# A change to a kernel

A Trainium2 kernel in raw Bass. Each change is traced through the code before it is run; then its result is given, and at the end why.

## The inputs

From the reference program:

~~~python
kernel_name = 'mk_decoder_postln_d1_seqx_r8_5a9664'
~~~

The reference program's inputs, by name, type and shape:

~~~text
x: float32 [64, 64, 128]
ctx_1024: float32 [64, 64, 128]
L0_attn_mask: bool [4, 256]
L0_attn_W_qk: float32 [128, 1024]
L0_attn_W_v: float32 [128, 128]
L0_attn_W_out: float32 [128, 128]
L0_attn_b_out: float32 [128]
L0_attn_conv: float32 [8, 21]
L0_xattn_w_igate: float32 [4, 384]
L0_xattn_b_igate: float32 [4]
L0_xattn_w_fgate: float32 [4, 384]
L0_xattn_b_fgate: float32 [4]
L0_xattn_ln_weight: float32 [128]
L0_ffn_shared_up: float32 [1, 128, 512]
L0_ffn_shared_down: float32 [1, 512, 128]
L0_ffn_routed_up: float32 [8, 128, 512]
L0_ffn_routed_down: float32 [8, 512, 128]
L0_ffn_router_w: float32 [128, 8]
~~~

## The kernel

This version passes the check below. Parts that the changes do not touch are left out, as marked.

~~~python
import concourse.bass as bass
from concourse import mybir
from contextlib import ExitStack
F32 = mybir.dt.float32
F32R = mybir.dt.float32r
BF16 = mybir.dt.bfloat16
I32 = mybir.dt.int32
ALU = mybir.AluOpType
ACT = mybir.ActivationFunctionType
AX = mybir.AxisListType
P = 128
B, S, D = 64, 64, 128
NT = B * S // P
GT = 4
NG = NT // GT
W = GT * P
H, DQ = 8, 64
# ... lines 18 to 47 left out
    def start(self, base):
        self.base, self.n = base, 0
# ... lines 50 to 52 left out
def spread(ap, shape):
    return ap.unsqueeze(len(shape) - 1).broadcast_to(shape)
def decoder_layer(nc, x, ctx_in, w_qk, w_v, w_out, b_out, conv, w_ig, b_ig, w_fg, b_fg, ln_w,
                  sh_up, sh_down, ro_up, ro_down, router_w, out):
    es = ExitStack()
    def sb(name, shape, dt=F32):
        return es.enter_context(nc.sbuf_tensor(name, shape, dt))
    def sem(name):
        return es.enter_context(nc.semaphore(name))
    pair = es.enter_context(nc.psum_tensor("pair", [P, 2, 512], F32))
    bank = [pair[:, n, :] for n in range(2)]
    bank += [es.enter_context(nc.psum_tensor(f"bank{n}", [P, 512], F32)) for n in range(2, 8)]
    x_tok = x.rearrange("(t a) s d -> (a s) t d", a=2)
    ctx_tok = ctx_in.rearrange("(t a) s d -> (a s) t d", a=2)
    out_tok = out.rearrange("(t a) s d -> (a s) t d", a=2)
    conv_pad = nc.dram_tensor("conv_pad", (H, P), F32, kind="Internal").ap()
    slots = nc.dram_tensor("slots", (E * REG + FILL_TILES * P, ROW), F32, kind="Internal").ap()
    routed = nc.dram_tensor("routed", (2 * B * S + DUMP * P, D), F32, kind="Internal").ap()
    tkr = sb("tkr", [P, NT, ROW])
    tok = tkr[:, :, 0:D]
    x2T = sb("x2T", [P, NT * P])
    total_in = sb("total_in", [P, NT, D])
    wup = sb("wup", [P, E * FF])
    wdn = sb("wdn", [P, E * FC * D])
    sup = sb("sup", [P, FF])
    sdn = sb("sdn", [P, FC, D])
    ident = sb("ident", [P, P])
    onesb = sb("onesb", [P, P], BF16)
    trib = sb("trib", [P, P], BF16)
    eps = sb("eps", [P, 1])
    bout = sb("bout", [P, D])
    wv = sb("wv", [P, D])
    wo = sb("wo", [P, D])
    wq_hi = sb("wq_hi", [P, H, D], F32R)
    wq_lo = sb("wq_lo", [P, H, D], F32R)
    xT_hi = [sb(f"xT_hi{n}", [P, W], F32R) for n in range(2)]
    xT_lo = [sb(f"xT_lo{n}", [P, W], F32R) for n in range(2)]
    cpad = sb("cpad", [H, P])
    cin = sb("cin", [H, 2 * MAXPOS + 1])
    bias = sb("bias", [P, H, S])
    gw = sb("gw", [2 * NH, 3 * D])
    gwT = sb("gwT", [P, 3, 2 * NH])
    HR = P // GT
    wg = [sb(f"wg{n}", [P, 2, HR]) for n in range(2)]
    bi = sb("bi", [P, 1])
    bf = sb("bf", [P, 1])
    lnw = sb("lnw", [P, D])
    rw = sb("rw", [P, E])
    flip = sb("flip", [S, P])
    xT = sb("xT", [P, W])
    zbuf = sb("zbuf", [P, max(H * W, NT * ROW)])
    z = [a[:, 0:H * W].rearrange("p (h w) -> p h w", h=H) for a in (zbuf, wup)]
    tk1 = zbuf[:, 0:NT * ROW].rearrange("p (t r) -> p t r", r=ROW)
    prob = sb("prob", [P, GT, H * S])
    wqk = prob[:, 0:2, :].rearrange("p a b -> p (a b)")
    wqk_cut = wqk.rearrange("p (w e c d) -> p w c e d", w=2, e=2, c=H // 2)
    wq_cut = [w[:, :, :].rearrange("p (w c) (e d) -> p w c e d", w=2, e=2) for w in (wq_hi, wq_lo)]
    negmax = sb("negmax", [P, GT, H])
# ... lines 111 to 117 stand in the diff
    mv = sb("mv", [P, GT, 2])
    lnv = sb("lnv", [P, GT])
    rstd = sb("rstd", [P, GT])
    cs = sb("cs", [P, GT, D])
    x1T = sb("x1T", [P, W])
    hankel = probT[0:S, :].rearrange("p (h s) -> p h s", h=H)
    xTp = [xT, x1T]
    cT = [sb(f"cT{n}", [P, W]) for n in range(2)]
    qblk = [sb(f"qblk{n}", [P, 2 * GT, NH, S]) for n in range(2)]
    vals = [sb(f"vals{n}", [P, GT, NH, DH + 1]) for n in range(2)]
    fpre = sb("fpre", [P, P])
    flog = sb("flog", [P, P])
    logf = sb("logf", [P, P])
    cumf = sb("cumf", [P, P])
    arow = sb("arow", [P, P])
    amax = sb("amax", [P, P])
    emx = sb("emx", [P, P])
    mrow = sb("mrow", [P, P])
    keep_s = sb("keep_s", [P, 2, S])
    drop_s = sb("drop_s", [P, 2, S])
    al = [sb(f"al{n}", [P, GT, 2, S]) for n in range(2)]
    onlymask = sb("onlymask", [P, 1])
    emul = sb("emul", [P, 1])
    rh = [sb(f"rh{n}", [P, 2, NH, S]) for n in range(2)]
    row = sb("row", [P, 2 * NH])
    a_add = sb("a_add", [P, 1])
    cen = sb("cen", [P, P])
    neps = sb("neps", [P, 1])
    decay = sb("decay", [P, 2, NH * S])
    cmat = sb("cmat", [P, 2, NH * S])
    floor = [sb(f"floor{n}", [P, GT, NH]) for n in range(2)]
    nrm = sb("nrm", [P, GT, NH])
    hst = [sb(f"hst{n}", [P, GT * NH, DH]) for n in range(2)]
    nsq = sb("nsq", [P, GT * NH])
    hsq = sb("hsq", [P, GT * NH, DH])
    hlw = sb("hlw", [P, GT * NH, DH])
    hva = sb("hva", [P, GT * NH])
    hln = sb("hln", [P, GT * NH])
    hrs = sb("hrs", [P, GT * NH])
    mvf = sb("mvf", [P, NT, 2])
    lnf = sb("lnf", [P, NT])
    rstdf = sb("rstdf", [P, NT])
    shift = sb("shift", [P, NT])
    lg = sb("lg", [P, RT, E])
    m8 = sb("m8", [P, RT])
    cand = sb("cand", [P, RT, E])
    hot = sb("hot", [P, 2, RT, E])
    hotb = sb("hotb", [P, RT, E], BF16)
    psum_e = sb("psum_e", [P, RT])
    p2nd = sb("p2nd", [P, RT])
    io_e = sb("io_e", [P, E])
    io_128 = sb("io_128", [1, NT])
    io_full = sb("io_full", [1, NT // 2])
    io_tau = sb("io_tau", [1, ALONE])
    io_reg = sb("io_reg", [1, E])
    cum = sb("cum", [1, NR + 1, E])
    one_row = sb("one_row", [1, P])
    sel = sb("sel", [P, 2, RT, E])
    slot = sb("slot", [P, 2, NT], I32)
    one8 = sb("one8", [1, E])
    cnt = sb("cnt", [1, E])
    padi = sb("padi", [1, E], I32)
    gt = sb("gt", [1, E, NT])
    ntile = sb("ntile", [1, E])
    ctile = sb("ctile", [1, E])
    skip = sb("skip", [1, E])
    capf = sb("capf", [1, E + 1])
    used = sb("used", [1, E + 1])
    more = sb("more", [1, E])
    tau0 = sb("tau0", [1, ALONE])
    tcmp = sb("tcmp", [1, ALONE, E])
    texp = sb("texp", [1, ALONE])
    texpi = sb("texpi", [1, ENTRIES], I32)
    toff = sb("toff", [1, ALONE])
    toffi = sb("toffi", [1, ENTRIES], I32)
    prefill = x2T[:, 0:DUMP * ROW].rearrange("p (b r) -> p b r", r=ROW)
    shT = [qblk[a][:, :, :, :].rearrange("p n h s -> p (n h s)").rearrange("p (c w) -> p c w", w=W) for a in range(2)]
    NX = 2 * NP
    xr = [zbuf[:, n * ROW:(n + 1) * ROW] for n in range(NX)]
    yr = [rh[0][:, :, :, :].rearrange("p a h s -> p (a h s)")[:, n * D:(n + 1) * D] for n in range(4)]
    xrT = cT[0][:, 0:2 * P].rearrange("p (a d) -> p a d", a=2)
    wst = [a[:, :, :].rearrange("p a b -> p (a b)") for a in (decay, cmat)]
    wst_hi, wst_lo = ([w[:, 4 * q:4 * q + 4, :].rearrange("p a b -> p (a b)") for q in range(2)] for w in (wq_hi, wq_lo))
    xp_hi, xp_lo = ([w[1][:, q * 2 * P:(q + 1) * 2 * P] for q in range(2)] for w in (xT_hi, xT_lo))
    x2_hi, x2_lo = ([w[:, 4 * n:4 * n + 4, :].rearrange("p a b -> p (a b)") for n in range(2)] for w in (wq_hi, wq_lo))
    sup_hi, sup_lo = xT_hi[0], xT_lo[0]
    hT = prob[:, 2:4, :]
    hTp = prob[:, :, :].rearrange("p (q b) (c a d) -> p q b c a d", q=2, c=2, a=2)
# ... lines 206 to 212 stand in the diff
    rstd1_ok x2_ok bsteps x2T_ps lg_ps lg_ok lmax_ok lexp_ok tokb_ok lnd_ok fl_ps hlw_ok
    tk_ok x2e_ok shift_ok rsteps hotb_ok rank_ps cum_ok slot_ok cnt_ok toff_ok st_pad iota_ok
    pre_ok mask_ok shu_ps sh_ok shd_ps shk_ps base_ok xr_ps xrT_ok up_ps wst_ok hT_ok y_ps y_ok passed_pool
    passed_dve passed_act passed_pe mv2_ok lnv2_ok rstd2_ok fina_ok find_ok tot_ps st_fin st_out""".split()
    s = {n: sem(n) for n in names}
    ld_xr = [sem(f"ld_xr{n}") for n in range(NP)]
    sc_y = [sem(f"sc_y{n}") for n in range(4)]
    ld_y = [sem(f"ld_y{n}") for n in range(NG)]
    scat = [sem(f"scat{n}") for n in range(NR)]
    def g4(t):
        return bass.ds(t, GT)
    SH_BANK = [0, 1, 7, 3]
    FIN_BANK = [4, 5, 0, 1, 2, 3, 6, 7]
    A_TILES = [(3, g + 1) for g in range(NG - 3)] + [(4, NG - 2), (0, NG - 2), (4, NG - 1)]
    D_TILES = [(1, g + 1) for g in range(NG - 3)] + [(0, NG - 3), (4, NG - 2), (0, NG - 2)]
    def total(t):
        g, k = t // GT, t % GT
        return bank[FIN_BANK[g]][:, k * D:(k + 1) * D]
    def x_bank(g):
        return bank[4 if g == 0 else 0]
    def places(r):
        return bank[5 if r < NR - 2 else 6][:, 264:264 + (RT + 1) * E]
    def c_bank(g):
        return bank[5 if g == 0 else 1]
    block = es.enter_context(nc.Block())
    @block.sync
    def _(sp):
        def load_x(g):
            r = slice(g * GT, g * GT + GT)
            if g > 1:
                sp.wait_ge(s["ld_tok"], 16 * (g - 1))
            sp.dma_start(tok[:, r, :], x_tok[:, r, :]).then_inc(s["ld_tok1" if g == 1 else "ld_tok"], 16)
        sp.dma_start(cin[:, :], conv).then_inc(s["ld_conv"], 16)
        load_x(0)
        sp.dma_start(wqk, w_qk).then_inc(s["ld_wqk"], 16)
        load_x(1)
        sp.dma_start(gw[0:NH, :], w_ig).then_inc(s["ld_gw"], 16)
        sp.dma_start(gw[NH:2 * NH, :], w_fg).then_inc(s["ld_gw"], 16)
        for dst, src in ((bi[:, :], bass.AP(tensor=b_ig.tensor, offset=0, ap=[[0, P // NH], [1, NH], [1, 1]])),
                         (bf[:, :], bass.AP(tensor=b_fg.tensor, offset=0, ap=[[0, P // NH], [1, NH], [1, 1]])),
                         (rw[:, :], router_w),
                         (lnw[:, :], bass.AP(tensor=ln_w.tensor, offset=0, ap=[[0, P], [1, D]]))):
            sp.dma_start(dst, src).then_inc(s["ld_small"], 16)
        sp.wait_ge(s["cpad_ok"], 3)
        sp.dma_start(conv_pad, cpad[:, :]).then_inc(s["st_cpad"], 16)
        sp.wait_ge(s["st_cpad"], 16)
        sp.dma_start(hankel, bass.AP(tensor=conv_pad.tensor, offset=0, ap=[[1, S], [P, H], [1, S]])).then_inc(s["ld_hank"], 16)
        for g in range(2, NG):
            load_x(g)
        sp.wait_ge(s["pre_ok"], 1)
        for n in range(FILL_TILES // DUMP):
            rows = slice(E * REG + n * DUMP * P, E * REG + (n + 1) * DUMP * P)
            if n > 0:
                sp.wait_ge(s["pr_ps"], 2 * n)
            sp.dma_start(slots[rows, :].rearrange("(b p) r -> p b r", p=P), prefill[:, :, :]).then_inc(s["st_out"], 16)
        sp.dma_start(sup[:, :], sh_up[0]).then_inc(s["ld_sh"], 16)
        sp.dma_start(sdn[:, :, :], sh_down[0].rearrange("(c p) h -> p c h", p=P)).then_inc(s["ld_sh"], 16)
        sp.dma_start(wdn[:, :].rearrange("p (e c h) -> p e c h", e=E, c=FC),
# ... lines 271 to 342 left out
    def _(pool):
        st = Steps(pool, s["const_p"])
        def x_lo(g, q):
            pool.wait_ge(s["xhi_ok"], g + 1)
            if not isinstance(g, int) or g >= 2:
                pool.wait_ge(s["z_ps"], H * (g - 1))
# ... lines 349 to 357 left out
        st(pool.affine_select(out=ident[:, :], in_=ident[:, :], compare_op=ALU.not_equal, fill=1.0,
                              base=0, pattern=[[-1, P]], channel_multiplier=1))
        st(pool.memset(flip[:, :], 0.0))
        st(pool.affine_select(out=flip[:, :].rearrange("p (a s) -> p a s", a=2), in_=flip[:, :].rearrange("p (a s) -> p a s", a=2),
                              compare_op=ALU.not_equal, fill=1.0, base=1 - S, pattern=[[0, 2], [1, S]], channel_multiplier=1))
        st(pool.memset(trib[:, :], 1.0))
        st(pool.affine_select(out=trib[:, :], in_=trib[:, :], compare_op=ALU.is_gt, fill=0.0, base=0,
                              pattern=[[1, P]], channel_multiplier=-1))
# ... lines 366 to 396 left out
        for a in range(2):
            mst(pool.tensor_scalar(drop_s[:, a, :].rearrange("p (i r) -> p i r", i=GT), key, BIG, None, ALU.mult))
# ... lines 399 to 407 left out
        mst(pool.tensor_scalar(onlymask[:, :], onlymask[:, :], -2.0 * BIG, None, ALU.mult))
        mst(pool.tensor_tensor(bi[:, :], bi[:, :], onlymask[:, :], ALU.add))
        def weighted(g):
# ... lines 411 to 413 left out
            pool.tensor_tensor(hlw[:, :, :].rearrange("p (k h) d -> p k (h d)", k=GT),
                               hst[g % 2][:, :, :].rearrange("p (k h) d -> p k (h d)", k=GT),
                               lnw[:, :].unsqueeze(1).broadcast_to([P, GT, D]), ALU.mult).then_inc(s["hlw_ok"], 1)
# ... lines 417 to 484 left out
        pool.wait_ge(s["s_ps"], NT)
# ... lines 486 to 488 left out
        pool.wait_ge(s["mask_ok"], N_MASK)
        for h in range(NH // 2, NH):
            pool.tensor_scalar(rh[0][:, :, h, :], amax[:, :].rearrange("p (a s) -> p a s", a=2),
                               row[:, NH + h:NH + h + 1], row[:, h:h + 1], ALU.mult, ALU.add).then_inc(s["rh_ok"], 1)
        for g in range(1, 5):
            weighted(g - 1)
        in_sixth()
        in_seventh()
        in_last()
        weighted(NG - 1)
        first = IN_B
        pool.wait_ge(s["shu_ps"], FC + 2)
        scatter(first)
        pool.wait_ge(s["x2T_ps"], NG - 1)
        scatter(first + 1)
        pool.wait_ge(s["shu_ps"], FC + FC)
        scatter(first + 2)
        pool.wait_ge(s["shk_ps"], 2)
        scatter(first + 3)
        pool.wait_ge(s["shd_ps"], 1)
        scatter(first + 4)
        pool.wait_ge(s["lg_ps"], NG - 1)
        scatter(first + 5)
        for g in range(2, NG):
            in_shared(g)
        pool.wait_ge(s["shk_ps"], 3 * (NG - 1) + 2)
        scatter(IN_LOOP - 2)
        pool.wait_ge(s["shd_ps"], NG)
        scatter(IN_LOOP - 1)
        def rows_out(t, n):
            pause(pool, s["y_ok"], t + 1, s["passed_pool"])
            pool.indirect_dma_start(routed, bass.IndirectOffsetOnAxis(ap=xr[n][:, :].bitcast(I32)[:, DEST:DEST + 1], axis=0),
                                    yr[n % 4][:, :], None).then_inc(sc_y[n % 4], 16)
        for t in range(2 * NX):
            rows_out(t, t % NX)
            if t % 2 == 0 and IN_LOOP + t // 2 < 2 * NT:
                scatter(IN_LOOP + t // 2)
        with pool.Fori(2, SLOT_TILES // NX) as i:
            for n in range(NX):
                rows_out(NX * i + n, n)
        for n in range(SLOT_TILES % NX):
            rows_out(SLOT_TILES - SLOT_TILES % NX + n, n)
    @block.scalar
    def _(act):
        def x_hi(g, q):
            act.wait_ge(s["xT_ok"], g + 1)
            if not isinstance(g, int) or g >= 2:
                act.wait_ge(s["z_ps"], H * (g - 1))
            act.activation(xT_hi[q][:, :], xTp[q][:, :], ACT.Copy).then_inc(s["xhi_ok"], 1)
        def x_evac(g, q):
            act.wait_ge(s["xT_ps"], g + 1)
            act.activation(xTp[q][:, :], bank[7][:, :], ACT.Copy).then_inc(s["xT_ok"], 1)
        def z_evac(g, h, q):
            act.wait_ge(s["z_ps"], H * g + h + 1)
            act.activation(z[q][:, h, :], bank[4 + h % 2][:, :], ACT.Copy).then_inc(s["z_ok"], 1)
        def exps(g, k):
            act.wait_ge(s["logit_ok"], GT * g + k + 1)
            act.activation(prob[:, k, :], prob[:, k, :], ACT.Exp).then_inc(s["exp_ok"], 1)
# ... lines 547 to 552 stand in the diff
            act.wait_ge(ln_sem, count)
            act.activation(r_out, ln_out, ACT.Exp, scale=-0.5).then_inc(r_sem, 1)
        def v_evac(g, first):
            act.wait_ge(s["v_ps"], g + 1)
            if not first:
                act.wait_ge(s["av_ps"], GT * g)
            for half in range(2):
                r = slice(half * S, half * S + S)
                act.activation(vblk[r, :, half, :], bank[7][r, :].rearrange("p (n d) -> p n d", d=DV),
                               ACT.Copy).then_inc(s["v_ok"], 1)
        def turned_x(g):
            act.wait_ge(s["x1T_ps"], g + 1)
            act.activation(xTp[g % 2][:, :], x_bank(g)[:, :], ACT.Copy).then_inc(s["x1T_ok"], 1)
        def turned_ctx(g):
            act.wait_ge(s["cT_ps"], g + 1)
            act.activation(cT[g % 2][:, :], c_bank(g)[:, :], ACT.Copy).then_inc(s["cT_ok"], 1)
        def queries(g, h):
            r = slice(h * DH, (h + 1) * DH)
            act.activation(qblk[g % 2][r, :, h, :], x_bank(g)[r, :].rearrange("p (n s) -> p n s", s=S),
                           ACT.Copy).then_inc(s["qblk_ok"], 1)
        def values(g):
            act.wait_ge(s["vc_ps"], g + 1)
            act.activation(vals[g % 2][:, :, :, 0:DH], c_bank(g)[:, :].rearrange("p (k h d) -> p k h d", k=GT, h=NH),
                           ACT.Copy).then_inc(s["vals_ok"], 1)
        def gates(g):
            act.wait_ge(s["g_ps"], g + 1)
            act.activation(flog[:, :], bank[7][:, 0:P], ACT.Abs, bias=bf[:, 0:1]).then_inc(s["fabs_ok"], 1)
            act.activation(fpre[:, :], bank[7][:, 0:P], ACT.Identity, bias=bf[:, 0:1])
            act.wait_ge(s["fabs_ok"], g + 1)
            act.activation(flog[:, :], flog[:, :], ACT.Exp, scale=-1.0).then_inc(s["fexp_ok"], 1)
            act.wait_ge(s["fexp_ok"], g + 1)
            act.activation(flog[:, :], flog[:, :], ACT.Ln, bias=1.0).then_inc(s["flog_ok"], 1)
        def maxima(g):
            act.wait_ge(s["mrow_ok"], g + 1)
            act.wait_ge(s["mask_ok"], N_MASK)
            act.activation(emx[:, :], mrow[:, :], ACT.Exp, scale=emul[:, 0:1]).then_inc(s["emx_ok"], 1)
            for h in range(NH if g > 0 else NH // 2):
                act.activation(rh[g % 2][:, :, h, :], amax[:, :].rearrange("p (a s) -> p a s", a=2), ACT.Identity,
# ... lines 591 to 596 stand in the diff
                turned_x(0)
            if more:
                z_evac(g + 1, 0, 1 - q)
# ... lines 600 to 605 stand in the diff
                z_evac(g + 1, 3, 1 - q)
# ... lines 607 to 612 stand in the diff
            if front:
                act.wait_ge(s["qzero_ok"], 2)
                for h in range(NH):
                    queries(0, h)
            if more:
                z_evac(g + 1, 4, 1 - q)
                z_evac(g + 1, 5, 1 - q)
            exps(g, 2)
            if turn:
                x_evac(g + 2, q)
# ... lines 623 to 628 stand in the diff
                z_evac(g + 1, 7, 1 - q)
            exps(g, 3)
        def rsqrt_a(g):
            rsqrt(s["mv_ok"], GT * g + GT, mv[:, :, 1], lnv[:, :], s["lnv_ok"], rstd[:, :], s["rstd_ok"], g + 1)
        act.preload_act_table_set("natural_log_exp_and_others")
        act.dma_start(wv[:, :], w_v).then_inc(s["ld_attn"], 16)
        act.dma_start(wo[:, :], w_out).then_inc(s["ld_attn"], 16)
        act.dma_start(bout[:, :], bass.AP(tensor=b_out.tensor, offset=0, ap=[[0, P], [1, D]])).then_inc(s["ld_attn"], 16)
        act.wait_ge(s["xT_ps"], 1)
        act.activation(xT_hi[0][:, :], bank[7][:, :], ACT.Copy).then_inc(s["xhi_ok"], 1)
        act.wait_ge(s["ld_wqk"], 16)
        for w in range(2):
            for e in range(2):
                act.activation(wq_cut[0][:, w, :, e, :], wqk_cut[:, w, :, e, :], ACT.Copy,
                               scale=DQ ** -0.5 if w == 0 else 1.0).then_inc(s["wq_ok"], 1)
        act.wait_ge(s["xlo_ok"], 1)
        x_evac(0, 0)
        for h in range(4):
            z_evac(0, h, 0)
        x_evac(1, 1)
        x_hi(1, 1)
        for h in range(4, H):
            z_evac(0, h, 0)
        act.wait_ge(s["const_v"], 1)
        group_a(0, 0, True, first=True)
        with act.Fori(0, (NG - 4) // 2) as i:
            for n in range(2):
                group_a(2 * i + 1 + n, 1 - n, True)
# ... lines 657 to 664 stand in the diff
            act.wait_ge(s["x2T_ps"], g + 1)
            act.activation(x2T[:, g * W:(g + 1) * W], bank[2][:, :], ACT.Copy).then_inc(s["x2e_ok"], 1)
        def probabilities(r):
            act.wait_ge(s["lmax_ok"], r + 1)
            act.activation(lg[:, :, :], lg[:, :, :], ACT.Exp).then_inc(s["lexp_ok"], 1)
        def floors(g):
            act.wait_ge(s["fl_ps"], g + 1)
            act.activation(floor[g % 2][:, :, :], bank[7][:, 2 * P:3 * P].rearrange("p (k r) -> p k r", k=GT)[:, :, 0:NH],
                           ACT.Copy).then_inc(s["floor_ok"], 1)
        def decays(g, k):
            act.wait_ge(s["dd_ps"], GT * g + k + 1)
            act.activation(decay[:, k % 2, :], bank[3 + k % 2][:, 256:512], ACT.Exp).then_inc(s["decay_ok"], 1)
        def heads_of(j):
            return bank[5 + j][:, 0:264].rearrange("p (n d) -> p n d", d=DH + 1)[:, :, 0:DH]
        def heads_keep(g):
            act.wait_ge(s["nrm_ok"], g + 1)
            if g >= 2:
                act.wait_ge(s["hlw_ok"], g - 1)
            for j in range(2):
                act.activation(hst[g % 2][:, 8 * j:8 * j + 8, :], heads_of(j), ACT.Copy).then_inc(s["h_ok"], 1)
        def squares(g):
            for j in range(2):
                act.activation(hsq[:, 8 * j:8 * j + 8, :], heads_of(j), ACT.Square).then_inc(s["hsq_ok"], 1)
            act.activation(nsq[:, :], nrm[:, :, :].rearrange("p k h -> p (k h)"), ACT.Square, scale=LN_EPS ** 0.5,
                           bias=neps[:, 0:1]).then_inc(s["nsq_ok"], 1)
        def rsqrt_h(g):
            act.wait_ge(s["hva_ok"], g + 1)
            act.activation(hln[:, :], hva[:, :], ACT.Ln).then_inc(s["hln_ok"], 1)
            act.wait_ge(s["hln_ok"], g + 1)
            act.activation(hrs[:, :], hln[:, :], ACT.Exp, scale=-0.5).then_inc(s["hrs_ok"], 1)
        def rsqrt_x(g):
            rsqrt(s["mv1_ok"], GT * g + GT, mv[:, :, 1], lnv[:, :], s["lnv1_ok"], rstd[:, :], s["rstd1_ok"], g + 1)
        def group_b(g):
            now, before, last = 0 <= g < NG, 0 <= g - 1 < NG, 0 <= g - 2 < NG
            after, second = 0 <= g + 1 < NG, 0 <= g + 2 < NG
            if now:
                floors(g)
            if before:
                heads_keep(g - 1)
            if g >= 4 and g % 2 == 0:
                probabilities((g - 4) // 2)
            if now:
                decays(g, 0)
            if before:
                squares(g - 1)
            if last:
                rsqrt_x(g - 2)
            if now:
                decays(g, 1)
            if after:
                queries(g + 1, 0)
                queries(g + 1, 1)
                gates(g + 1)
                values(g + 1)
            if before:
                rsqrt_h(g - 1)
            if now:
                decays(g, 2)
# ... lines 723 to 728 left out
            if last:
# ... lines 730 to 818 left out
        def last_rstd(g):
            r = slice(g * GT, g * GT + GT)
            act.wait_ge(s["mv2_ok"], GT * g + GT)
            act.activation(lnf[:, r], mvf[:, r, 1], ACT.Ln, bias=eps[:, 0:1]).then_inc(s["lnv2_ok"], 1)
            act.wait_ge(s["lnv2_ok"], g + 1)
            act.activation(rstdf[:, r], lnf[:, r], ACT.Exp, scale=-0.5).then_inc(s["rstd2_ok"], 1)
        def last_act(g):
            act.wait_ge(s["shift_ok"], min(g + 1, NG - 1))
            for t in range(g * GT, g * GT + A_TILES[g][0]):
                m = act.activation(fin[:, t, :], total(t), ACT.Identity, scale=rstdf[:, t:t + 1], bias=shift[:, t:t + 1])
# ... lines 829 to 836 left out
    def _(pe):
# ... lines 838 to 844 left out
        def x_turn(g):
# ... lines 846 to 850 left out
            if g >= 2:
                pe.wait_ge(s["ld_tok"], 16 * g)
                pe.wait_ge(s["v_ok"], 2 * (g - 1))
# ... lines 854 to 856 left out
        def z_mm(g, h):
# ... lines 858 to 860 left out
            if g > 0 or h >= 2:
                pe.wait_ge(s["z_ok"], H * g + h - 1)
            mm(bank[4 + h % 2][:, :], wq_hi[:, h, :], xh[:, :], start=True, stop=False)
            mm(bank[4 + h % 2][:, :], wq_lo[:, h, :], xh[:, :], start=False, stop=False)
            mm(bank[4 + h % 2][:, :], wq_hi[:, h, :], xl[:, :], start=False, stop=True).then_inc(s["z_ps"], 1)
        def proj(g, k):
            pe.wait_ge(s["oT_ok"], GT * g + k + 1)
            mm(bank[2 + k % 2][:, 264:264 + D], oT[k % 2][:, :], wo[:, :], start=True, stop=True).then_inc(s["pr_ps"], 1)
        def scores(g, k):
            if k == 0:
                pe.wait_ge(s["z_ok"], H * g + H)
# ... lines 872 to 880 left out
            m.then_inc(s["s_ps"], 1)
        def values(g):
# ... lines 883 to 890 left out
            m.then_inc(s["v_ps"], 1)
        def prob_turn(g, k):
            pe.wait_ge(s["exp_ok"], GT * g + k + 1)
            pe.wait_ge(s["pT_ok"], GT * g + k + 1)
            for j in range(4):
                m = pe.transpose(bank[6][:, j * P:(j + 1) * P], prob[:, k, j * P:(j + 1) * P], ident[:, :])
            m.then_inc(s["pT_ps"], 1)
        def heads(g, k):
            pe.wait_ge(s["pT_ok"], GT * g + k + 2)
            pe.wait_ge(s["res_ok"], GT * g + k + 3)
            if k == 0:
                pe.wait_ge(s["v_ok"], 2 * g + 2)
# ... lines 903 to 909 left out
            m.then_inc(s["av_ps"], 1)
        def group_a(g):
            more, first, last = g + 1 < NG, g == 0, g == NG - 1
# ... lines 913 to 917 left out
            if last:
# ... lines 919 to 939 left out
            if last:
# ... lines 941 to 948 left out
            if last:
# ... lines 950 to 953 left out
            if last:
                pe.wait_ge(s["pT_ok"], GT * g + 3)
# ... lines 956 to 960 left out
            if last:
# ... lines 962 to 1002 left out
        for h in range(H):
            if h % 4 == 0:
                pe.wait_ge(s["wqlo_ok"], 2 + h // 2)
# ... lines 1006 to 1099 left out
        def group_b(g):
            now, last = 0 <= g < NG, 0 <= g - 2 < NG
# ... lines 1102 to 1118 left out
            if last:
# ... lines 1120 to 1139 left out
            if last:
# ... lines 1141 to 1270 left out
        first = 2 * MATES
# ... lines 1272 to 1289 left out
    def _(dve):
        tt, tsc, stt = dve.tensor_tensor, dve.tensor_scalar, dve.scalar_tensor_tensor
        dve.sem_inc(s["res_ok"], GT)
        dve.sem_inc(s["pT_ok"], 1)
        st = Steps(dve, s["vsteps"])
        dve.wait_ge(s["ld_conv"], 16)
        lo = S - 1 - MAXPOS
        nn = 2 * MAXPOS + 1
        dve.tensor_copy(cpad[:, lo:lo + nn], cin[:, :]).then_inc(s["cpad_ok"], 1)
        dve.tensor_copy(cpad[:, 0:lo], cin[:, 0:1].broadcast_to([H, lo])).then_inc(s["cpad_ok"], 1)
        dve.tensor_copy(cpad[:, lo + nn:P], cin[:, nn - 1:nn].broadcast_to([H, P - lo - nn])).then_inc(s["cpad_ok"], 1)
        st(dve.memset(eps[:, :], LN_EPS))
        st(dve.memset(onesb[:, :], 1.0))
        st(dve.memset(one8[:, :], 1.0))
        st(dve.memset(vblk[:, :, :, :], 0.0))
        st(dve.memset(dblk[:, :, :], 0.0))
        st(dve.memset(dblk[0:S, 0, :], 1.0))
        st(dve.memset(dblk[S:P, 1, :], 1.0))
        dve.wait_ge(s["xhi_ok"], 1)
        tt(xT_lo[0][:, :], bank[7][:, :], xT_hi[0][:, :], ALU.subtract).then_inc(s["xlo_ok"], 1)
        for w in range(2):
            for e in range(2):
                dve.wait_ge(s["wq_ok"], 2 * w + e + 1)
                stt(wq_cut[1][:, w, :, e, :], wqk_cut[:, w, :, e, :], DQ ** -0.5 if w == 0 else 1.0, wq_cut[0][:, w, :, e, :],
                    ALU.mult, ALU.subtract).then_inc(s["wqlo_ok"], 1)
        for q in range(2):
            st(dve.memset(vals[q][:, :, :, DH:DH + 1], 1.0))
        st(dve.memset(keep_s[:, :, :], 1.0))
        st(dve.memset(keep_s[:, :, 0], 0.0))
        st(dve.memset(neps[:, :], LN_EPS ** 0.5 * 1e-6))
        st(dve.memset(one_row[:, :], 1.0))
        dve.sem_inc(s["const_v"], 1)
        dve.wait_ge(s["ld_small"], 16 * 4)
        st(tsc(lnw[:, :], lnw[:, :], 1.0, None, ALU.add))
        dve.wait_ge(s["gwT_ps"], 1)
        st(dve.tensor_copy(gwT[:, :, :], bank[6][:, 0:24].rearrange("p (a b) -> p a b", a=3)))
        st(tt(gwT[:, 1, :], gwT[:, 1, :], gwT[:, 2, :], ALU.add))
        for n in range(2):
            for ty, cols in ((0, NH), (1, 0)):
                st(dve.tensor_copy(wg[n][:, ty, :].rearrange("p (j h) -> p j h", h=NH),
                                   gwT[:, n, cols:cols + NH].unsqueeze(1).broadcast_to([P, HR // NH, NH])))
        dve.wait_ge(s["const_p"], 2)
        st(dve.tensor_reduce(row[:, :], ident[:, :].rearrange("p (k r) -> p r k", k=GT)[:, 0:2 * NH, :], AX.X, ALU.add))
        st(dve.tensor_reduce(a_add[:, :], row[:, NH:2 * NH], AX.X, ALU.add))
        st(tsc(a_add[:, :], a_add[:, :], -1.0, None, ALU.mult))
        st(dve.tensor_reduce(onlymask[:, :], ident[:, :].rearrange("p (i r) -> p i r", i=GT)[:, :, HR // 2:HR], AX.XY, ALU.add))
        dve.sem_inc(s["gw_ok"], 1)
        dve.wait_ge(s["hank_ps"], 1)
        dve.tensor_copy(bias[:, :, :].rearrange("p h s -> p (h s)"), bank[2][:, :]).then_inc(s["bias_ok"], 1)
        dve.wait_ge(s["bias_ok"], 1)
        def layernorm(g, mv_sem, rstd_sem, src, dst, done):
            dve.wait_ge(rstd_sem, g + 1)
            for k in range(GT):
                tsc(dst[:, k, :], src[:, k, :], mv[:, k, 0:1], rstd[:, k:k + 1],
                    ALU.subtract, ALU.mult).then_inc(done, 1)
        def scores(g, k, st):
            dve.wait_ge(s["s_ps"], GT * g + k + 1)
            p3 = prob[:, k, :].rearrange("p (h j) -> p h j", h=H)
            tt(prob[:, k, :].rearrange("p (e x) -> p e x", e=2), pair[:, :, 0:256],
               bias[:, :, :].rearrange("p (e c) j -> p e (c j)", e=2), ALU.add).then_inc(s["read_ok"], 1)
# ... lines 1350 to 1359 stand in the diff
                dve.wait_ge(s["tokb_ok"], g + 1)
            tt(res[:, k, :], bank[2 + k % 2][:, 264:264 + D], tok[:, g * GT + k, :], ALU.add).then_inc(s["res_ok"], 1)
            dve.wait_ge(s["res_ok"], GT * g + k + 1 + GT)
            dve.bn_stats(stats[:, k, :], res[:, k, :]).then_inc(s["stat_ok"], 1)
# ... lines 1364 to 1370 stand in the diff
        ist = Steps(dve, s["igsteps"])
        I_STEPS = 4
        def front_rows(g):
            ist.start(g * I_STEPS)
            if g == 0:
                dve.wait_ge(s["mask_ok"], N_MASK)
            dve.wait_ge(s["flog_ok"], g + 1)
            ist(stt(logf[:, :], fpre[:, :], 0.0, flog[:, :], ALU.min, ALU.subtract))
            ist(dve.tensor_tensor_scan(cumf[:, :], keep_s[:, :, :].rearrange("p a s -> p (a s)"), logf[:, :], 0.0,
                                       ALU.mult, ALU.add))
            ist(stt(arow[:, :], bank[7][:, P:2 * P], bi[:, 0:1], cumf[:, :], ALU.add, ALU.subtract))
        def front_max(g):
            if g > 0:
                dve.wait_ge(s["rh_ok"], NH * g)
            ist(dve.tensor_tensor_scan(amax[:, :], drop_s[:, :, :].rearrange("p a s -> p (a s)"), arow[:, :], 0.0,
                                       ALU.add, ALU.max))
            tt(mrow[:, :], cumf[:, :], amax[:, :], ALU.add).then_inc(s["mrow_ok"], 1)
            assert ist.n == I_STEPS
        def front_keys(g):
            for k in range(GT):
                r = slice(k * HR, k * HR + NH)
# ... lines 1392 to 1428 stand in the diff
        bst = Steps(dve, s["bsteps"])
        def score(g, k):
            t = GT * g + k
            dve.wait_ge(s["decay_ok"], t + 1)
            if t >= 2:
                dve.wait_ge(s["u_ps"], t - 1)
            stt(cmat[:, k % 2, :], bank[3 + k % 2][:, 0:256], DH ** -0.5, decay[:, k % 2, :],
                ALU.mult, ALU.mult).then_inc(s["c_ok"], 1)
        def normaliser(g):
            dve.wait_ge(s["u_ps"], GT * g + GT)
            dve.wait_ge(s["floor_ok"], g + 1)
            for j in range(2):
                u = bank[5 + j][:, 0:264].rearrange("p (n d) -> p n d", d=DH + 1)
                m = dve.tensor_reduce(nrm[:, 2 * j:2 * j + 2, :].rearrange("p k h -> p (k h)"), u[:, :, DH:DH + 1], AX.X, ALU.max,
                                      apply_absolute_value=True)
                if j == 1:
                    bst(m)
            stt(nrm[:, :, :], floor[g % 2][:, :, :], 1e11, nrm[:, :, :], ALU.min, ALU.max).then_inc(s["nrm_ok"], 1)
        def logits_out(g):
            if g >= 2 and g % 2 == 0:
                dve.wait_ge(s["hotb_ok"], g // 2)
            pause(dve, s["lg_ps"], g + 1, s["passed_dve"])
            dve.tensor_copy(lg[:, (g % 2) * GT:(g % 2) * GT + GT, :], bank[2][:, 0:GT * E].rearrange("p (k e) -> p k e", k=GT)).then_inc(s["lg_ok"], 1)
        def variance(g):
            dve.wait_ge(s["hsq_ok"], 2 * g + 2)
            bst(dve.tensor_reduce(hva[:, :], hsq[:, :, :], AX.X, ALU.add))
            dve.wait_ge(s["nsq_ok"], g + 1)
            stt(hva[:, :], hva[:, :], 1.0 / DH, nsq[:, :], ALU.mult, ALU.add).then_inc(s["hva_ok"], 1)
        def residual_b(g):
            dve.wait_ge(s["hrs_ok"], g + 1)
            dve.wait_ge(s["hlw_ok"], g + 1)
            tt(hlw[:, :, :], hlw[:, :, :], spread(hrs[:, :], [P, GT * NH, DH]), ALU.mult).then_inc(s["hn_ok"], 1)
            dve.wait_ge(s["hn_ok"], g + 1)
            h3 = hlw[:, :, :].rearrange("p (k h) d -> p k (h d)", k=GT)
            tt(res[:, :, :], h3, tok[:, g4(g * GT), :], ALU.add).then_inc(s["res1_ok"], 1)
            dve.wait_ge(s["res1_ok"], g + 1)
        def moments_b(g):
            for k in range(GT):
                m = dve.bn_stats(stats[:, k, :], res[:, k, :])
            m.then_inc(s["lnd_ok"], 1)
            pause(dve, s["lnd_ok"], g + 1, s["passed_dve"])
            for k in range(GT):
                dve.bn_aggr(mv[:, k, :], stats[:, k, :]).then_inc(s["mv1_ok"], 1)
        def x2_out(g):
            layernorm(g, s["mv1_ok"], s["rstd1_ok"], res, tok[:, g * GT:g * GT + GT, :], s["x2_ok"])
        r = Steps(dve, s["rsteps"])
        full = [P, RT, E]
        first_expert = io_e[:, :].unsqueeze(1).broadcast_to(full)
        def route_logits(b):
            dve.wait_ge(s["lg_ok"], 2 * b + 2)
            r(dve.tensor_reduce(m8[:, :], lg[:, :, :], AX.X, ALU.max))
            tt(lg[:, :, :], lg[:, :, :], spread(m8[:, :], full), ALU.subtract).then_inc(s["lmax_ok"], 1)
        def route_choice(b):
            dve.wait_ge(s["lexp_ok"], b + 1)
            if b > 0:
                dve.wait_ge(s["rank_ps"], b)
                dve.wait_ge(s["slot_ok"], b)
            r(stt(cand[:, :, :], lg[:, :, :], 1.0, first_expert, ALU.is_equal, ALU.mult))
            r(dve.tensor_reduce(m8[:, :], cand[:, :, :], AX.X, ALU.max))
            r(tt(hot[:, 0, :, :], cand[:, :, :], spread(m8[:, :], full), ALU.is_equal))
            r(dve.tensor_reduce(psum_e[:, :], lg[:, :, :], AX.X, ALU.add))
        def route_second(b):
            r(stt(lg[:, :, :], hot[:, 0, :, :], -2.0, lg[:, :, :], ALU.mult, ALU.add))
            r(dve.tensor_reduce(p2nd[:, :], lg[:, :, :], AX.X, ALU.max))
            r(tt(cand[:, :, :], lg[:, :, :], spread(p2nd[:, :], full), ALU.is_equal))
            r(tt(cand[:, :, :], cand[:, :, :], first_expert, ALU.mult))
            r(dve.tensor_reduce(m8[:, :], cand[:, :, :], AX.X, ALU.max))
        def route_hot(b):
            r(tt(hot[:, 1, :, :], cand[:, :, :], spread(m8[:, :], full), ALU.is_equal))
            tt(hotb[:, :, :], hot[:, 0, :, :], hot[:, 1, :, :], ALU.add).then_inc(s["hotb_ok"], 1)
        def route_gates(b):
            c = slice(b * RT, b * RT + RT)
            r(dve.reciprocal(tkr[:, c, GATE], psum_e[:, :]))
            r(tt(tk1[:, c, GATE], p2nd[:, :], tkr[:, c, GATE], ALU.mult))
        def route_slots(b):
# ... lines 1504 to 1506 left out
            r(tt(sel[:, :, :, :], at[:, 0:RT * E].rearrange("p (t e) -> p t e", e=E).unsqueeze(1).broadcast_to([P, 2, RT, E]),
                 hot[:, :, :, :], ALU.mult))
            dve.tensor_reduce(slot[:, :, b * RT:b * RT + RT], sel[:, :, :, :], AX.X, ALU.max).then_inc(s["slot_ok"], 1)
        def tiles_of(rows, edge):
            r(tt(cnt[:, :], rows, io_reg[:, :], ALU.subtract))
            n = edge.shape[-1]
            r(tt(gt[:, :, 0:n], spread(cnt[:, :], [1, E, n]), edge[:, :].unsqueeze(1).broadcast_to([1, E, n]), ALU.is_gt))
            r(dve.tensor_reduce(ntile[:, :], gt[:, :, 0:n], AX.X, ALU.add))
        def table(lo, n, tau, unit):
            tiles, to = [1, n, E], slice(lo, lo + n)
            r(tt(tcmp[:, 0:n, :], ctile[:, :].unsqueeze(1).broadcast_to(tiles), spread(io_tau[:, 0:n], tiles), ALU.is_le))
# ... lines 1518 to 1520 left out
            r(tt(tcmp[:, 0:n, :], tcmp[:, 0:n, :], skip[:, :].unsqueeze(1).broadcast_to(tiles), ALU.mult))
            r(dve.tensor_reduce(toff[:, 0:n], tcmp[:, 0:n, :], AX.X, ALU.add))
            r(stt(toff[:, 0:n], tau[:, 0:n], float(unit), toff[:, 0:n], ALU.mult, ALU.add))
            dve.tensor_copy(toffi[:, to], toff[:, 0:n]).then_inc(s["toff_ok"], 1)
        def spend(n, first=False):
            r(tsc(capf[:, 1:E + 1], ctile[:, :], float(n), None, ALU.min))
            if first:
                r(tt(used[:, 0:E], capf[:, 1:E + 1], capf[:, 0:E], ALU.subtract))
            else:
                r(tt(gt[:, :, 0], capf[:, 1:E + 1], capf[:, 0:E], ALU.subtract))
                r(tt(used[:, 0:E], used[:, 0:E], gt[:, :, 0], ALU.add))
        def first_table():
            dve.wait_ge(s["cum_ok"], NR // 2)
            tiles_of(cum[:, NR // 2, :], io_full)
            r(dve.tensor_tensor_scan(ctile[:, :], one8[:, :], ntile[:, :], 0.0, ALU.mult, ALU.add))
            r(tsc(skip[:, :], ntile[:, :], -2.0 * P, float(REG), ALU.mult, ALU.add))
# ... lines 1537 to 1540 left out
        def next_table(n, rows, edge, lo, count, unit):
            tiles_of(rows, edge)
            r(tt(more[:, :], used[:, 1:E + 1], used[:, 0:E], ALU.subtract))
            r(tsc(tau0[:, :], io_tau[:, :], used[:, 0:1], None, ALU.add))
            r(tt(ntile[:, :], ntile[:, :], used[:, 0:E], ALU.subtract))
            r(dve.tensor_tensor_scan(ctile[:, :], one8[:, :], ntile[:, :], 0.0, ALU.mult, ALU.add))
            r(tt(ntile[:, :], more[:, :], ntile[:, :], ALU.subtract))
            r(tsc(skip[:, :], ntile[:, :], float(unit), float(REG), ALU.mult, ALU.add))
# ... lines 1549 to 1554 left out
        def third_table():
# ... lines 1556 to 1559 left out
            r(tsc(used[:, 0:E], used[:, 0:E], 2.0, None, ALU.mult))
        def alone_table():
            next_table(3, cum[:, NR, :], io_128, MATES, ALONE, P)
        def base(g):
            dve.wait_ge(s["shd_ps"], g + 1)
            r = slice(g * GT, g * GT + GT)
            stt(total_in[:, r, :], tok[:, r, :], 2.0, bank[4 + g % 2][:, :].rearrange("p (k d) -> p k d", k=GT),
                ALU.mult, ALU.add).then_inc(s["base_ok"], 1)
        def group_b(g):
            now, before, last, after = 0 <= g < NG, 0 <= g - 1 < NG, 0 <= g - 2 < NG, 0 <= g + 1 < NG
# ... lines 1570 to 1576 left out
            if last:
# ... lines 1578 to 1613 left out
            if last:
# ... lines 1615 to 1626 left out
        def x2_low(g):
# ... lines 1628 to 1630 left out
            tt(x2_lo[g % 2], x2T[:, g * W:(g + 1) * W], x2_hi[g % 2], ALU.subtract).then_inc(s["xlo_ok"], 1)
        dve.wait_ge(s["const_p"], N_TABLES)
        for g in range(NG):
            group_b(g)
            if g == 2:
                dve.wait_ge(s["xhi_ok"], NG + 1)
                tt(sup_lo[:, :], sup[:, :], sup_hi[:, :], ALU.subtract).then_inc(s["xlo_ok"], 1)
# ... lines 1638 to 1673 left out
        def y_out(t, n, times):
# ... lines 1675 to 1677 left out
            tsc(yr[n % 4][:, :], bank[6 + n % 2][:, 0:D], xr[n % NX][:, GATE:GATE + 1], None,
                ALU.mult).then_inc(s["y_ok"], 1)
        def w_low(p, q):
            e = dve.value_load(texpi[0:1, bass.ds(p, 1)], min_val=0, max_val=E - 1)
            pause(dve, s["wq_ok"], 5 + p, s["passed_dve"])
            tt(wst_lo[q], wup[:, bass.ds(e * FF, FF)], wst_hi[q], ALU.subtract).then_inc(s["wst_ok"], 2)
        def rows_low(p, q):
            dve.wait_ge(s["xhi_ok"], 2 * NG + 2 + p)
            tt(xp_lo[q], bank[q][:, 0:2 * P], xp_hi[q], ALU.subtract).then_inc(s["xrT_ok"], 2)
# ... lines 1687 to 1709 left out
        first = 2 * MATES
# ... lines 1711 to 1733 left out
        def shifts(g):
            r = slice(g * GT, g * GT + GT)
            dve.wait_ge(s["rstd2_ok"], g + 1)
            stt(shift[:, r], mvf[:, r, 0], -1.0, rstdf[:, r], ALU.mult, ALU.mult).then_inc(s["shift_ok"], 1)
        def fourth(g, lo, hi):
            if g != NG - 2:
                dve.wait_ge(s["fina_ok"], A_TILES[g][1])
            for t in range(g * GT + lo, g * GT + hi):
                m = tsc(fin[:, t, :], total(t), mvf[:, t, 0:1], rstdf[:, t:t + 1], ALU.subtract, ALU.mult)
# ... lines 1743 to 1774 left out
~~~

## The check

Each version is built for the chip and then run in the instruction-level simulator with its race detector on. The run must end, and the outputs must be finite and agree with the reference within bounds. A version can fail by a data race, a semaphore race, a deadlock, NaN or inf, wrong values, a read of memory that it has not written, or a refusal by the build. The simulator fills memory that was never written with NaN and refuses most reads of bytes that still belong to an earlier tile.

## Change 1, to the kernel above

~~~diff
--- before.py
+++ after.py
@@ -111,7 +111,8 @@
     probT = sb("probT", [P, GT * P])
     vblk = sb("vblk", [P, GT * 8, 2, DV])
     dblk = sb("dblk", [P, 2, DV])
-    rden = sb("rden", [P, P])
+    lden = sb("lden", [P, P])
+    rden = [sb(f"rden{n}", [P, P]) for n in range(2)]
     oT = [sb(f"oT{n}", [P, P]) for n in range(2)]
     res = sb("res", [P, GT, D])
     stats = sb("stats", [P, GT, 6])
@@ -206,7 +207,7 @@
     y0, y1, fin = (a[:, :].rearrange("p (t d) -> p t d", d=D) for a in (wup, wdn, x2T))
     names = """ld_tok ld_tok1 ld_wqk ld_conv ld_hank hank_ps bias_ok qzero_ok ld_attn ld_small ld_gw ld_wup ld_wdn ld_sh st_cpad cpad_ok
     const_p const_v wq_ok read_ok gwT_ps gw_ok vsteps xT_ps xT_ok xhi_ok xlo_ok
-    wqlo_ok z_ps z_ok s_ps v_ps v_ok logit_ok exp_ok pT_ps pT_ok av_ps oT_ok pr_ps
+    wqlo_ok z_ps z_ok s_ps v_ps v_ok logit_ok exp_ok pT_ps pT_ok av_ps lden_ok rden_ok oT_ok pr_ps
     res_ok stat_ok mv_ok lnv_ok rstd_ok x1_ok asteps cs_ok x1T_ps x1T_ok cT_ps cT_ok g_ps
     vc_ps nrm_ok nsq_ok fabs_ok fexp_ok flog_ok igsteps al_ok rh_ok mrow_ok emx_ok floor_ok qblk_ok
     vals_ok dd_ps decay_ok c_ok u_ps h_ok hsq_ok hva_ok hn_ok hln_ok hrs_ok res1_ok mv1_ok lnv1_ok
@@ -547,6 +548,11 @@
         def pT_evac(g, k):
             act.wait_ge(s["pT_ps"], GT * g + k + 1)
             act.activation(probT[:, :], bank[6][:, :], ACT.Copy).then_inc(s["pT_ok"], 1)
+        def shares(g, k):
+            act.wait_ge(s["av_ps"], GT * g + k + 1)
+            act.activation(lden[:, :], bank[2 + k % 2][:, P:2 * P], ACT.Ln).then_inc(s["lden_ok"], 1)
+            act.wait_ge(s["lden_ok"], GT * g + k + 1)
+            act.activation(rden[k % 2][:, :], lden[:, :], ACT.Exp, scale=-1.0).then_inc(s["rden_ok"], 1)
         def rsqrt(mv_sem, need, src, ln_out, ln_sem, r_out, r_sem, count):
             act.wait_ge(mv_sem, need)
             act.activation(ln_out, src, ACT.Ln, bias=eps[:, 0:1]).then_inc(ln_sem, 1)
@@ -591,6 +597,7 @@
                                scale=row[:, NH + h:NH + h + 1], bias=row[:, h:h + 1]).then_inc(s["rh_ok"], 1)
         def group_a(g, q, more, turn=True, first=False, front=False):
             if not first:
+                shares(g - 1, 2)
                 pT_evac(g - 1, 3)
             if front:
                 turned_ctx(0)
@@ -600,6 +607,8 @@
                 z_evac(g + 1, 1, 1 - q)
             exps(g, 0)
             v_evac(g, first)
+            if not first:
+                shares(g - 1, 3)
             pT_evac(g, 0)
             if more:
                 z_evac(g + 1, 2, 1 - q)
@@ -607,6 +616,7 @@
             exps(g, 1)
             if front:
                 gates(0)
+            shares(g, 0)
             if not first:
                 rsqrt_a(g - 1)
             pT_evac(g, 1)
@@ -623,6 +633,7 @@
                 x_hi(g + 2, q)
             if front:
                 values(0)
+            shares(g, 1)
             pT_evac(g, 2)
             if more:
                 z_evac(g + 1, 6, 1 - q)
@@ -657,8 +668,10 @@
         group_a(NG - 3, 1, True)
         group_a(NG - 2, 0, True, turn=False)
         group_a(NG - 1, 1, False, turn=False, front=True)
+        shares(NG - 1, 2)
         pT_evac(NG - 1, 3)
         maxima(0)
+        shares(NG - 1, 3)
         rsqrt_a(NG - 1)
         turned_ctx(1)
         def x2_keep(g):
@@ -1350,10 +1363,9 @@
             dve.wait_ge(s["read_ok"], GT * g + k + 1)
             st(dve.tensor_reduce(negmax[:, k, :], p3, AX.X, ALU.max))
             tt(p3, p3, spread(negmax[:, k, :], [P, H, S]), ALU.subtract).then_inc(s["logit_ok"], 1)
-        def head_out(g, k, st):
-            dve.wait_ge(s["av_ps"], GT * g + k + 1)
-            st(dve.reciprocal(rden[:, :], bank[2 + k % 2][:, P:2 * P]))
-            tt(oT[k % 2][:, :], bank[2 + k % 2][:, 0:P], rden[:, :], ALU.mult).then_inc(s["oT_ok"], 1)
+        def head_out(g, k):
+            dve.wait_ge(s["rden_ok"], GT * g + k + 1)
+            tt(oT[k % 2][:, :], bank[2 + k % 2][:, 0:P], rden[k % 2][:, :], ALU.mult).then_inc(s["oT_ok"], 1)
         def residual(g, k):
             dve.wait_ge(s["pr_ps"], GT * g + k + 1)
             if k == 0:
@@ -1364,7 +1376,7 @@
             pause(dve, s["stat_ok"], GT * g + k + 1, s["passed_dve"])
             dve.bn_aggr(mv[:, k, :], stats[:, k, :]).then_inc(s["mv_ok"], 1)
         ast = Steps(dve, s["asteps"])
-        A_STEPS = 2 * GT
+        A_STEPS = GT
         def x1_out(g):
             layernorm(g, s["mv_ok"], s["rstd_ok"], res, tok[:, g4(g * GT), :], s["x1_ok"])
             dve.wait_ge(s["x1_ok"], GT * g + GT)
@@ -1392,37 +1404,34 @@
                 m = dve.tensor_copy(al[g % 2][r, k, :, :].rearrange("p a s -> p (a s)"), arow[r, :])
             m.then_inc(s["al_ok"], 1)
         def group_a(g, first=False, last=False):
-            ast.start(0 if first else g * A_STEPS - 1)
+            ast.start(g * A_STEPS)
             scores(g, 0, ast)
             if not first:
-                head_out(g - 1, 3, ast)
                 residual(g - 1, 2)
+                head_out(g - 1, 3)
             scores(g, 1, ast)
-            head_out(g, 0, ast)
             if not first:
                 residual(g - 1, 3)
+            head_out(g, 0)
             scores(g, 2, ast)
-            head_out(g, 1, ast)
+            residual(g, 0)
+            head_out(g, 1)
             if not first:
                 x1_out(g - 1)
-            residual(g, 0)
             scores(g, 3, ast)
-            head_out(g, 2, ast)
+            residual(g, 1)
+            head_out(g, 2)
             if last:
-                residual(g, 1)
                 front_rows(0)
                 front_max(0)
                 front_keys(0)
-            if not last:
-                residual(g, 1)
-            assert ast.n == A_STEPS - (1 if first else 0)
+            assert ast.n == A_STEPS
         group_a(0, first=True)
         with dve.Fori(1, NG - 1) as g:
             group_a(g)
         group_a(NG - 1, last=True)
-        ast.start(NG * A_STEPS - 1)
-        head_out(NG - 1, 3, ast)
         residual(NG - 1, 2)
+        head_out(NG - 1, 3)
         residual(NG - 1, 3)
         x1_out(NG - 1)
         dve.wait_ge(s["const_p"], N_CONST)
~~~

### Trace

1. The diff, hunk by hunk.
 - Buffers: `rden` becomes a pair; `lden` is new. Growth is 1024 bytes per partition.
 - Names: `lden_ok` and `rden_ok` are added.
 - ACT: `shares(g, k)` reads columns P:2P of bank 2 or 3, writes `lden` with Ln, then `rden[k % 2]` with Exp.
 - ACT `group_a` and its tail: calls to `shares` are inserted for tiles (g-1,2), (g-1,3), (g,0), (g,1), and for the last group's 2 and 3.
 - DVE `head_out`: the reciprocal goes; it waits on `rden_ok` and multiplies.
 - `A_STEPS` becomes GT, and `ast.start` changes with it.
 - DVE `group_a` and its tail: each `residual` moves before the neighbouring `head_out`, and `residual(g, 0)` moves before `x1_out(g - 1)`. This touches `res`, `stats`, `mv`, `rstd`, `tok`.

2. Is `lden` written before it is read? `act.wait_ge(s["lden_ok"], GT * g + k + 1)` stands between Ln and Exp. With t = 4g+k, calls run in t order: 0, 1, 2, 3, 4, and so on. Each Ln raises the count by one, so the wait for t+1 is exact. The next Ln overwrites `lden` only after its `av_ps` wait, whose `heads` waited for the `pT_ok` of a `pT_evac` issued after the previous Exp on the same ACT queue, which the Trainium skill gives as strict FIFO. It also requires semaphore protection for same-engine read-after-write, and that is present.

3. Can `rden[k % 2]` be overwritten while DVE still reads tile t-2? `shares` waits for `av_ps` at t+1. `heads` waits `pe.wait_ge(s["res_ok"], GT * g + k + 3)`. `res_ok` starts at 4, so t+3 means residual t-2 is done. That residual waited on `pr_ps`, whose `proj` waited on `oT_ok` from head_out t-2. For t=2: `res_ok` 5, residual 0, proj 0, head_out 0. Closed.

4. Is there a bank conflict on bank 2 or 3? The same chain puts residual t-2, which reads the same bank at columns 264 onward, before heads t and therefore before Ln t. The multiply of tile t waits for `rden_ok`, after Ln. `proj` t waits for `oT_ok`. ACT, DVE and PE thus take the bank in turn for this path. Closed on the printed lines.

5. Are values and operands legal? The columns formerly fed a reciprocal as softmax denominators: sums of exponentials after the row maximum is subtracted, so at least about 1. Ln and Exp share the preloaded `natural_log_exp_and_others`. ACT may read fp32 PSUM and write SBUF. exp(-ln d) gives 1/d with a small error. Closed.

6. Do the step counts hold? `scores` makes one `st` call, at `negmax`, and each group has four. `head_out` now makes none. `assert ast.n == A_STEPS` gives 4, and `ast.start(g * A_STEPS)` gives bases 0, 4, ..., 28. The tail uses no `ast`. Closed.

7. Can ACT block on `shares`?
 - Tile (g-1,2): heads needs pT_ok 4(g-1)+4, supplied by `pT_evac(g-1, 2)` in the previous group, and residual (g-1,0), earlier on DVE.
 - Tile (g-1,3): `v_evac` for a non-first group already waits `av_ps` at 4g, so the new wait adds nothing.
 - Tile (g,0): heads needs pT_ok 4g+2, which with the initial 1 is `pT_evac(g, 0)`, already issued before it.
 - Tile (g,1): heads needs `pT_evac(g, 1)`, also before it.
 The body of PE `group_a` is left out, so its full order cannot be checked. No cycle appears in printed waits.

8. Does the DVE reordering respect `res`, which has only GT slots? Old order: head_out(g,1), x1_out(g-1), residual(g,0). New order: residual(g,0), head_out(g,1), x1_out(g-1).
 Trip g=1:
 - During group 0 and early group 1, residuals (0,0) to (0,3) fill `res[:, 0..3, :]`.
 - `residual(1, 0)` runs `tt(res[:, k, :], ...)` with k=0, replacing tile (0,0).
 - Then `x1_out(0)` calls `layernorm`, whose `tsc(dst[:, k, :], src[:, k, :], mv[:, k, 0:1], rstd[:, k:k + 1], ...)` reads `res[:, 0, :]`.
 It finds tile (1,0), and writes that into `tok[:, 0, :]` as x1 of tile 0. No copy of the old slot is kept.

9. Could a wait in residual save the slot? Its printed waits are `pr_ps`, `tokb_ok` for k=0, `res_ok` and `stat_ok`. DVE executes in program order, so x1_out cannot come earlier. The overwrite is certain. Middle trip g=4: tile (3,0) is lost. Last, g=7: tile (6,0) is lost. Group 7 itself survives, since the tail ends with residual(7,3), then x1_out(7). Seven tiles of 32 receive the following group's first tile.

10. What of `mv`? `bn_aggr(mv[:, k, :], ...)` of residual(g,0) overwrites slot 0, while ACT's `rsqrt_a(g - 1)` reads `mv[:, :, 1]`. Formerly x1_out's wait on `rstd_ok` kept them apart. Now residual(g,0) waits for `pr_ps` 4g+1, back through head_out(g,0) to `shares(g, 0)`, and ACT issues `rsqrt_a(g - 1)` after that. Those links alone do not order the read.

11. Is there another link? If PE issues `heads(g, 1)` before `proj(g, 0)`, heads waits for pT_ok 4g+3, from `pT_evac(g, 1)`, which ACT issues after rsqrt_a with its `lnv_ok` wait. The Ln read would then be complete before `pr_ps` rises. The former DVE order, head_out(g,1) before residual(g,0), suits that PE order but does not establish it. The deciding PE lines are left out, so a data race is possible and not shown.

12. Is the wrong x1 finite? `rstd` is valid for either tile and the data are ordinary activations. No NaN source appears. The mismatched row goes into `tok`, the cross layer, routing and output, far beyond rounding error.

13. Weighing: the overwrite of `res[:, 0, :]` before `x1_out(g - 1)` holds on every schedule. A race on `mv[:, 0, :]` would be reported first if `proj(g, 0)` precedes `heads(g, 1)` on PE. The forecast is finite wrong values, with the data race as the main alternative.

Verdict before the run: it gives wrong values (chance of passing: 3 in 100).

### Result

The version failed with a data race.

~~~text
RaceCondition: Single-core race (core 0)
WRITE(mv) without proper synchronization with prior op READ(mv) which is Activation instruction #59, but this WRITE is only synchronized with Activation instructions through #58.
Prior Instruction I-1930 : ACT Activation wait:S[mv_ok]>=R[Activation_tmp_1879] out=[dt.float32@lnv_set:[[4, 128], [1, 4]]] in=[dt.float32@mv_set+1:[[8, 128], [2, 4]], dt.float32@eps_set:[[1, 128], [1, 1]], 1, 0] func=ActivationFunctionType.Ln  update:S[lnv_ok]++1
Current Instruction I-8867 : DVE BNStatsAggregate out=[dt.float32@mv_set:[[8, 128], [1, 2]]] in=[dt.float32@stats_set:[[24, 128], [1, 6]]]  update:S[mv_ok]++1
~~~

## Trying a fix

Steps 10 and 11 found this: I-1930 is the Ln of `rsqrt_a(g - 1)`, ACT #59, and I-8867 is `bn_aggr` of `residual(g, 0)` into `mv` slot 0, ordered only through #58. Restoring `x1_out(g - 1)` first supplies its `rstd_ok` wait and also mends step 8's `res` overwrite.

~~~diff
--- before.py
+++ after.py
@@ -1415,8 +1415,8 @@
             head_out(g, 0)
             scores(g, 2, ast)
-            residual(g, 0)
             head_out(g, 1)
             if not first:
                 x1_out(g - 1)
+            residual(g, 0)
             scores(g, 3, ast)
             residual(g, 1)
~~~

`x1_out(g - 1)` again reads `res`, `mv` and `rstd` before `residual(g, 0)` refills slot 0, and its `rstd_ok` wait orders both ACT reads of `rsqrt_a`. `head_out(g, 1)` needs `shares(g, 1)`, whose `heads(g, 1)` asks only for residual (g-1,3), so no printed wait forms a cycle. Step counts and space do not move. The left-out PE order and a second race hidden by the first remain the risk. Chance of passing: 87 in 100.

The patched version passed the check.

The run confirms that `x1_out(g - 1)` before `residual(g, 0)` cures the race; it was not run on a chip. The Ln and Exp shares stay. Given up is `residual(g, 0)` ahead of `head_out(g, 1)`. The forecast's "asks only for residual (g-1,3)" is false: `heads(g, 1)` also waits for `pT_ok` 4g+3, from `pT_evac(g, 1)`, which ACT issues before `shares(g, 1)`.

## Why change 1 failed

The rule comes from the code and the message: a slot may be rewritten only once its last read on the other engine is ordered before the write, by one semaphore wait or by a chain of them. Before the change, `rstd_ok` followed the Exp, and `act.wait_ge(ln_sem, count)` put that after the Ln. After the change, the printed chain puts the write only behind the Exp of `shares(g, 0)`, which comes before the Ln of `rsqrt_a(g - 1)` in ACT's order, so it says nothing of that Ln.

A chip would also give wrong values: DVE order makes the `res` loss certain, and the Trainium skill says engines synchronize only through semaphores. No chip run was made.

The trace in hindsight. Step 13 went wrong in ranking: it put the overwrite of `res[:, 0, :]` first because it "holds on every schedule". That fault appears only when outputs are compared, while the detector stops at the unordered `mv` access. Step 10 had the exact pair and chain: "Those links alone do not order the read."

Step 11 named a PE order, `heads(g, 1)` before `proj(g, 0)`, that would protect the read, and said that this was not established. The message shows that no such link ordered the read. The printed DVE hunk moved x1_out's wait on `rstd_ok` behind the write, which favoured the race. Step 13's remark that the race would be reported first "if `proj(g, 0)` precedes `heads(g, 1)` on PE" was the condition to weigh more.

The second fault, in steps 8 and 9, is real by DVE program order, but its wrong values were never compared, since the run stopped at the race. The patched version has neither fault. The counts in steps 3, 6 and 7 recount correctly.

To carry over. When a reorder moves a consumer's wait behind the refill of a shared slot, check every engine that read the slot, and rank an access no printed edge orders above a values fault seen only at the end.
